# A change to a kernel

A Trainium2 kernel in raw Bass. Each change is traced through the code before it is run; then its result is given, and at the end why.

## The inputs

From the reference program:

~~~python
kernel_name = 'mk_flamingo_gated_d1_seqx_r4_4ac406'
~~~

The reference program's inputs, by name, type and shape:

~~~text
x: float32 [128, 128, 256]
ctx_1024: float32 [128, 128, 256]
fside_Bx16xSxS2_0: float32 [128, 16, 128, 128]
g_xattn: float32 [1]
g_ffn: float32 [1]
L0_xattn_Wq: float32 [256, 256]
L0_xattn_bq: float32 [256]
L0_xattn_Aq: float32 [8, 256]
L0_xattn_Bq: float32 [256, 8]
L0_xattn_Wk: float32 [256, 256]
L0_xattn_bk: float32 [256]
L0_xattn_Ak: float32 [8, 256]
L0_xattn_Bk: float32 [256, 8]
L0_xattn_Wv: float32 [256, 256]
L0_xattn_bv: float32 [256]
L0_xattn_Av: float32 [8, 256]
L0_xattn_Bv: float32 [256, 8]
L0_ffn_Wg: float32 [256, 8]
L0_ffn_bg: float32 [8]
L0_ffn_W1: float32 [8, 256, 256]
L0_ffn_b1: float32 [8, 256]
L0_ffn_W2: float32 [8, 256, 256]
L0_ffn_b2: float32 [8, 256]
~~~

## The kernel

This version passes the check below. Parts that the changes do not touch are left out, as marked.

~~~python
from contextlib import ExitStack
import concourse.bass as bass
from concourse import mybir
F32 = mybir.dt.float32
I32 = mybir.dt.int32
BF16 = mybir.dt.bfloat16
ALU = mybir.AluOpType
ACT = mybir.ActivationFunctionType
AX = mybir.AxisListType
P = 128
N = 128
HID = 256
KC = HID // P
HEADS = 16
D = HID // HEADS
RANK = 8
# ... lines 17 to 20 left out
U = 8
# ... lines 22 to 37 left out
STRIP = 32
STRIPS = P // STRIP
C_ID, C_G, C_BQ, C_BK, C_WG, C_BG, C_IDS = 0, 128, 130, 132, 134, 150, 158
C_FIRST = 166
C_TRI, C_ONE, C_RUN, C_BASE, C_HALF, C_ODD, C_EVEN, C_PART = 166, 294, 422, 454, 486, 487, 488, 489
C_TAKE, C_EB, C_JUMP, C_NEXT, C_ROW, C_ACC, C_LATER, C_END = 492, 524, 532, 549, 566, 567, 607, 608
class At:
    def __init__(self, i, k, width):
        self.i, self.k, self.width = i, k, width
    def slot(self, m):
        return self.k % m
    def n(self, mul=1, add=0):
        v = self.k * mul + add
        return self.i * (self.width * mul) + v
    def per(self, m, mul=1, add=0):
        v = (self.k // m) * mul + add
        return self.i * (self.width // m * mul) + v
    def minus(self, lag):
        return At(self.i, self.k - lag, self.width)
    def reached(self, least):
        return not isinstance(self.i, int) or self.i * self.width + self.k >= least
def run_steps(eng, first, last, width, loop_rounds, body, heads=None, later=0):
    a, b = loop_rounds
    for s in range(first, a * width + later):
        body(0, s)
    with eng.bass.Fori(a, b, engines=bass.OrderedEngineSet([eng.engine]), head_slot=heads) as i:
        for k in range(later, width + later):
# ... lines 65 to 71 stand in the diff
        def sb(name, shape, dt=F32):
# ... lines 73 to 78 stand in the diff
        vacant = sb("vacant", [P, 2 * ROW])
        ident = cst[:, C_ID:C_ID + P]
        tri, ones = sb("tri", [P, P], BF16), sb("ones", [P, P], BF16)
        minus_half = sb("minus_half", [P, 1])
        take = cst[:, C_TAKE:C_TAKE + 32]
        half_rows = [cst[:, C_EVEN:C_EVEN + 1], cst[:, C_ODD:C_ODD + 1]]
        run_on = cst[:, C_RUN:C_RUN + 32]
        add_on = cst[:, C_ACC:C_ACC + 40]
        ebase = cst[:, C_BASE:C_BASE + 32].rearrange("p (j e) -> p j e", e=EXPERTS)
        W = {w: sb(f"w{w}", [P, KC, HID]) for w in "qkv"}
        lora = sb("lora", [STRIP * 3, 2 * HID])
        bq_col, bk_col = cst[:, C_BQ:C_BQ + KC], cst[:, C_BK:C_BK + KC]
        bk_half = sb("bk_half", [P, 2, KC])
        bv_all = sb("bv_all", [P, HID])
        bg_all, g_raw = cst[:, C_BG:C_BG + EXPERTS], cst[:, C_G:C_G + 2]
        wg_sb = cst[:, C_WG:C_WG + KC * EXPERTS].rearrange("p (c e) -> p c e", c=KC)
        tg, tg_gelu = sb("tg", [P, 2]), sb("tg_gelu", [P, 1])
# ... lines 96 to 102 stand in the diff
        V = sb("V", [P, 8, HEADS, CELL])
        PT = sb("PT", [P, 2, HEADS * P])
        OT = sb("OT", [P, HEADS // 4 * P])
# ... lines 106 to 108 left out
        xn2, x2id = x2n[:, :, 0:HID], x2n[:, :, HID]
        ln = x2n[:, :, HID + 1:HID + 9].rearrange("p t (n c) -> p t n c", c=4)
        x2 = sb("x2", [P, 2, HID])
        x2T = sb("x2T", [P, 8, KC, P])
        LT = sb("LT", [P, P])
        wg_pad = sb("wg_pad", [P, KC, CELL])
        st, mv = sb("st", [P, 2, 6]), sb("mv", [P, 2, 2])
# ... lines 116 to 146 left out
        w2_sb = CT[:].rearrange("p s c t -> p s (c t)")
        xgT = sb("xgT", [P, 2, KC, FT])
        hT = sb("hT", [P, 2, KC, FT])
        w1_sb = sb("w1_sb", [P, 4, KC * HID + KC])
        b2_all = sb("b2_all", [P, EXPERTS, HID])
        og = sb("og", [P, 2, HALVES, HID])
        x2g = QT[:]
        inv = sb("inv", [P, 8, HALVES])
# ... lines 155 to 161 stand in the diff
        pos_ps = o_ps[:, 1:HEADS:4, D + 4:D + 4 + EXPERTS]
        cnt_ps = o_ps[:, 2, D + 4:D + 4 + EXPERTS]
        early_ps = o_ps[0:1, 3:8:4, D + 4:D + 4 + EXPERTS]
        row_ps = b_o[0:1, P:3 * P]
        def far(t):
            return isinstance(t.i, int) and 4 <= t.k < EARLY
        def w1_of(t):
            if not far(t):
                return w1_sb[:, t.slot(4)]
            return sc[:, 0, 1026:1540] if t.k == 6 else sc[:, t.k - 4, 0:514]
        def w2_of(t):
            if not far(t):
                return w2_sb[:, t.slot(4)]
            return sc[:, 1, 1026:1538] if t.k == 6 else sc[:, t.k - 4, 514:1026]
        def weights_there(eng, t, landed):
            if far(t):
                eng.wait_ge(far_in[t.k - 4], 32)
            elif t.reached(EARLY) and t.slot(4) < EARLY - 4:
                eng.wait_ge(landed[t.slot(4)], t.per(4, 16))
            else:
                eng.wait_ge(landed[t.slot(4)], t.per(4, 16, 16))
# ... lines 183 to 186 left out
        def y_bank(t):
            return bank[6] if t.slot(2) == 0 else bank[7] if t.reached(EARLY) else bank[4]
        s_w, s_ab = {w: sem(f"s_w{w}") for w in "qkv"}, sem("s_ab")
        s_cst, s_id, s_b, s_warm = (sem(t) for t in ("s_cst", "s_id", "s_b", "s_warm"))
        s_bv, b2_in, b2_ok = sem("s_bv"), sem("b2_in"), sem("b2_ok")
        vacant_ok, vacant_out, tail_out = sem("vacant_ok"), sem("vacant_out"), sem("tail_out")
        s_setp, s_setd, s_seta, s_setg = sem("s_setp"), sem("s_setd"), sem("s_seta"), sem("s_setg")
        s_setb, s_setr, s_ones, s_tri = (sem(t) for t in ("s_setb", "s_setr", "s_ones", "s_tri"))
        x_in = [sem(f"x_in{i}") for i in range(8)]
# ... lines 196 to 204 stand in the diff
        tr_ready, pt_ready = sem("tr_ready"), sem("pt_ready")
        o_ready, y_ok = sem("o_ready"), sem("y_ok")
        ot_ready, ot_evac = sem("ot_ready"), sem("ot_evac")
        rden_ok, x2_ok = sem("rden_ok"), sem("x2_ok")
        x2_out = [sem(f"x2_out{i}") for i in range(8)]
        x2t_ready, x2t_evac = sem("x2t_ready"), sem("x2t_evac")
        l_ok, lmax_ok, best_ok, run_ok, oh_ok, cnt_ok = (
            sem(t) for t in ("l_ok", "lmax_ok", "best_ok", "run_ok", "oh_ok", "cnt_ok"))
        id_ok, xb_ok = sem("id_ok"), sem("xb_ok")
        lt_ready, lt_evac, s_wg = sem("lt_ready"), sem("lt_evac"), sem("s_wg")
        pos_ok, where_ok, slotf_ok, slot_ok = (sem(t) for t in ("pos_ok", "where_ok", "slotf_ok", "slot_ok"))
        s_tab0, s_tab, eb_ok, eb_ready, tab_ok = (
            sem(t) for t in ("s_tab0", "s_tab", "eb_ok", "eb_ready", "tab_ok"))
        w1_in = [sem(f"w1_in{i}") for i in range(4)]
        w2_in = [sem(f"w2_in{i}") for i in range(4)]
        far_in = [sem(f"far_in{i}") for i in range(EARLY - 4)]
        ids_ok, inv_ok, x2g_ok, x2b_ok = (sem(t) for t in ("ids_ok", "inv_ok", "x2g_ok", "x2b_ok"))
        xg_in = [sem(f"xg_in{i}") for i in range(8)]
        gt_ready, gt_evac, h_ready, h_ok, y_ready, og_ok = (
# ... lines 224 to 230 stand in the diff
        LOOP = (2, N // U - 1)
        FIRST, LAST = -6, N + 8
        FLOOP = (1, TILES // FU - 1)
        FFIRST, FLAST = EARLY - 4, TILES + 1
        block = ctx.enter_context(nc.Block())
        def seq(i, k, lag):
            t = At(i, k - lag, U)
            if isinstance(i, int) and not 0 <= i * U + k - lag < N:
                return None
            return t
# ... lines 241 to 265 left out
        def turn_bank(t, q):
            if q < 2 or not isinstance(t.i, int) or t.k < N - 2:
                return b_t[q % 2]
            return b_s[q - 2] if t.k == N - 2 else b_s[4 - q]
        def norms_at(i, k):
            which = [n for n, lag in enumerate((-5, 2)) if seq(i, k, lag)]
            return (which[0], which[-1] + 1) if which else None
        @block.sync
        def _(sp):
            def load(dst, src, done):
# ... lines 276 to 282 stand in the diff
                        sp.wait_ge(k_ready, t.per(2, KC, -3 * KC))
                        sp.nop(nofuse=True)
                        sp.wait_ge(v_ready, t.n(1, -6))
                        sp.nop(nofuse=True)
                    sp.dma_start(CT[:, t.k // 2 % 4], ctx_in[t.per(2)]).then_inc(ctx_inn[t.k // 2 % 4], 16)
                if t:
# ... lines 289 to 297 stand in the diff
                        sp.wait_ge(tr_ready, t.n(4, -12))
                        sp.nop(nofuse=True)
                    if not t.reached(1):
                        sp.wait_ge(s_w["k"], 16)
                    for h in range(0, HEADS, 8):
                        sp.dma_start(sc[:, t.slot(4), h * P:(h + 8) * P],
                                     bias[t.n(), :, h * P:(h + 8) * P]).then_inc(bias_in[t.slot(4)], 16)
                if isinstance(i, int) and k == 2:
# ... lines 306 to 308 left out
                    sp.dma_start(b2_all[:].rearrange("p e h -> p (e h)"), b2.rearrange("(a e) h -> a (e h)", a=1)
                                 .partition_broadcast(P)).then_inc(b2_in, 16)
# ... lines 311 to 320 left out
            def load_weights(t):
                e = sp.value_load(tile_e[0:1, bass.ds(t.n(), 1)], min_val=0, max_val=EXPERTS - 1)
                sp.dma_start(w1_of(t), w1[e]).then_inc(far_in[t.k - 4] if far(t) else w1_in[t.slot(4)], 16)
                sp.dma_start(w2_of(t), w2[e]).then_inc(far_in[t.k - 4] if far(t) else w2_in[t.slot(4)], 16)
# ... lines 325 to 367 left out
        def _(pool):
            nc.gpsimd.memset(minus_half[:], -0.5).then_inc(s_setg, 1)
            nc.gpsimd.memset(x2n[:, :, HID:ROW], 0.0).then_inc(s_setg, 1)
            pool.wait_ge(s_setg, 2)
            def subtract_max(t, h):
                pool.wait_ge(s_used, t.n(4, 2 * h + 2))
# ... lines 374 to 376 left out
            def step(i, k):
                cur = seq(i, k, 0)
# ... lines 379 to 385 left out
                if norms:
                    a, b = norms
                    here, row = At(i, k, U), (k - 2) % 8
                    ahead, done = seq(i, k, -5), seq(i, k, 2)
                    if done and done.reached(8):
                        pool.wait_ge(x2_out[row], done.per(8, 16))
                    if ahead:
                        pool.wait_ge(mv_ok[0], ahead.n(1, 1))
                    if done:
                        pool.wait_ge(mv_ok[1], done.n(1, 1))
                    pool.nop(nofuse=True)
                    nc.gpsimd.tensor_scalar(ve[:, a:b], mv[:, a:b, 1], EPS, None, ALU.add).then_inc(ve_ok, 1)
                    pool.wait_ge(ve_ok, here.n(1, 6))
                    nc.gpsimd.tensor_tensor(ln[:, row, a:b, 0], ve[:, a:b], minus_half.broadcast_to([P, b - a]),
# ... lines 400 to 411 stand in the diff
                    nc.gpsimd.tensor_tensor(x_sb[:, t.slot(8), :], x_sb[:, t.slot(8), :], bv_all[:], ALU.add
                                            ).then_inc(xb_ok, 1)
                t = seq(i, k, 9)
# ... lines 415 to 422 left out
            def scatter(t):
                pool.wait_ge(slot_ok, t.per(4, 1, 1))
                pool.wait_ge(id_ok, t.per(4, 1, 1))
                pool.wait_ge(xn2_ok, t.n(1, 1))
# ... lines 427 to 447 left out
        def _(pe):
            mm = nc.tensor.matmul
# ... lines 450 to 453 left out
            for c in range(KC):
                for n in range(3):
                    rows = slice(STRIP * n, STRIP * n + RANK)
                    ins = mm(bank[SETUP_BANKS[n]][:, c * HID:(c + 1) * HID], lora[rows, c * P:(c + 1) * P],
                             lora[rows, HID:2 * HID], start=True, stop=True, tile_position=(STRIP * n, 0))
                    if c == KC - 1:
                        ins.then_inc(s_setp, 1)
# ... lines 461 to 466 stand in the diff
                    pe.wait_ge(q_evac, t.per(2, 1, 1))
                    pe.wait_ge(k_evac, t.per(2, 1, 1))
                if t.reached(1):
                    pe.wait_ge(s_used, t.n(4))
                for c in range(KC):
                    for j in range(STRIPS):
                        rows = slice(STRIP * j, STRIP * j + STRIP)
                        ins = mm(b_s[j][:, 2 * P * c:2 * P * c + 2 * P], QT[rows, pair, c, P * sq:P * sq + P],
                                 KT[rows, pair, c, sq].rearrange("p e k -> p (e k)"), start=True, stop=True,
                                 tile_position=(STRIP * j, 0))
                        if c == KC - 1:
                            ins.then_inc(s_ready, 1)
            def turn(t, q, lt=None):
# ... lines 480 to 482 left out
                if near_end and q >= 2:
                    if t.k == N - 2:
                        pe.wait_ge(s_used, 4 * (N - 1) + q - 1)
                    elif q == 2:
                        pe.wait_ge(s_used, 4 * N)
                    else:
                        pe.wait_ge(pt_ready, 4 * (N - 2) + 4)
                elif near_end and t.k == N - 1:
                    pe.wait_ge(pt_ready, 4 * (N - 2) + q + 1)
                elif q >= 2 or t.reached(1):
                    pe.wait_ge(pt_ready, t.n(4, q - 1))
                if q == 1 and lt:
                    pe.wait_ge(lt_evac, lt.per(4, 1, 1))
                for h in range(4):
# ... lines 497 to 505 stand in the diff
                    j = h % 4
                    ins = mm(b_x[CELL * j:CELL * j + CELL, P * (h // 4):P * (h // 4) + P],
                             V[:, t.slot(8), h, :], PT[:, t.slot(2), P * h:P * h + P],
                             start=True, stop=True, tile_position=(0, CELL * j))
                ins.then_inc(ot_ready, 1)
            def tile_rows():
                pe.wait_ge(eb_ok, 2)
                for n in range(2):
                    ins = nc.tensor.transpose(row_ps[:, P * n:P * n + P], tile_eb[:, n:n + 1], ident)
                ins.then_inc(eb_ready, 1)
            def project(w, t, moving, ready):
                if not t.reached(1):
                    pe.wait_ge(s_setd, SETUP_W[w])
                for o in range(KC):
                    for c in range(KC):
                        ins = mm(b_s[o][:, 0:2 * P], W[w][:, c, o * P:o * P + P], moving[:, c, :],
# ... lines 522 to 532 stand in the diff
                if gate and gate.slot(4) == 3:
                    if fin:
                        pe.wait_ge(pt_ready, fin.n(4, 4))
                    if not gate.reached(4):
                        pe.wait_ge(s_wg, 2)
                    pe.wait_ge(x2t_evac, gate.n(1, 1))
# ... lines 539 to 544 left out
                if isinstance(i, int) and k == N - 5:
                    pe.wait_ge(eb_ok, 1)
                scored = isinstance(i, int) and k == N
                if scored:
                    turn(prev, 0)
                    turn(prev, 1)
# ... lines 551 to 557 stand in the diff
                elif prev:
                    turn(prev, 0)
                    turn(prev, 1, gate if gate and gate.slot(4) == 3 else None)
                ins = None
                if old:
                    pe.wait_ge(x2_ok, old.n(1, 1))
                elif was_gate:
                    pe.wait_ge(l_ok, was_gate.per(4, 1, 1) if was_gate.slot(4) == 3 else was_gate.per(4))
                if fin:
                    pe.wait_ge(ot_evac, fin.n(1, 1))
                    for g in range(HEADS // 4):
                        ins = nc.tensor.transpose(b_o[:, P * g:P * g + P], OT[:, P * g:P * g + P], ident)
                if gate and gate.slot(4) == 3:
                    pe.wait_ge(lt_evac, gate.per(4, 1, 1))
                    ins = mm(log_ps, LT[:], take, start=True, stop=True)
                if grp and grp.slot(4) == 3:
# ... lines 574 to 576 left out
                    pe.wait_ge(cnt_ok, grp.per(4, 1, 1))
# ... lines 578 to 589 left out
                elif gate or grp:
                    pe.nop(nofuse=True).then_inc(o_ready, 1)
                if isinstance(i, int) and k in (N - 2, N - 1):
                    turn_rows(early[k - N + 2])
                if cur and (qry or ky):
                    pe.wait_ge(s_used, cur.n(4, 2))
# ... lines 596 to 621 stand in the diff
                    first_product(early[0])
                    first_product(early[1])
                if old:
                    pe.wait_ge(xn2_ok, old.n(1, 1))
                    if cur:
                        pe.wait_ge(s_used, cur.n(4, 4))
                    else:
                        pe.wait_ge(s_used, 4 * N)
                        pe.wait_ge(x2t_evac, old.n())
                    for c in range(KC):
# ... lines 632 to 647 stand in the diff
            early = [At(0, k, FU) for k in range(5)]
            def turn_rows(t):
                if t:
                    pe.wait_ge(xg_in[t.slot(8)], t.per(8, 16, 16))
# ... lines 652 to 713 left out
        def _(act):
            for n in range(3):
                act.dma_start(lora[STRIP * n:STRIP * n + RANK, :], lora_in[n]).then_inc(s_ab, 16)
            for w, wt in (("v", wvT), ("q", wqT), ("k", wkT)):
                act.dma_start(W[w][:], wt).then_inc(s_w[w], 16)
            act.wait_ge(s_id, 16)
# ... lines 720 to 732 stand in the diff
                pair = t.k // 2 % 2
                if t.reached(4):
                    act.wait_ge(s_ready, t.n(4, -8))
                for o in range(KC):
                    act.wait_ge(k_ready, t.per(2, KC, o + 1))
                    for e in range(2):
                        ins = nc.scalar.activation(
# ... lines 740 to 751 stand in the diff
                    act.wait_ge(o_ready, t.n())
                nc.scalar.copy(OT[:], b_x[:]).then_inc(ot_evac, 1)
            def probs(t, q):
                act.wait_ge(tr_ready, t.n(4, q + 1))
                if q == 0 and t.reached(2):
                    act.wait_ge(ot_ready, t.n(1, -1))
# ... lines 758 to 764 stand in the diff
                        act.wait_ge(l_ok, gate.per(4))
                    nc.scalar.copy(LT[:], b_lt).then_inc(lt_evac, 1)
                scored = isinstance(i, int) and k == N
                if scored:
                    probs(prev, 0)
                    probs(prev, 1)
                if fin and not (isinstance(i, int) and k == N + 1):
                    copy_output(fin)
                if scored:
                    probs(prev, 2)
                    probs(prev, 3)
                if prev and not scored:
# ... lines 777 to 785 stand in the diff
                    gelu(early[0])
                if isinstance(i, int) and k == N + 2:
# ... lines 788 to 795 stand in the diff
                    act.wait_ge(v_ready, val.n(1, 1))
# ... lines 797 to 819 stand in the diff
                    act.wait_ge(gt_ready, t.n(1, 1))
                    if t.reached(2):
                        act.wait_ge(h_ready, t.n(1, -1))
                    rows = P * halves(t)
                    nc.scalar.copy(xgT[:, t.slot(2), :, 0:rows],
                                   turned_bank(t)[:].rearrange("p (c t) -> p c t", t=FT)[:, :, 0:rows]
                                   ).then_inc(gt_evac, 1)
            def gelu(t):
                if t:
# ... lines 829 to 831 left out
                    for o in range(KC):
                        ins = nc.scalar.activation(hT[:, t.slot(2), o, 0:P * halves(t)],
                                                   h_bank(t)[:, FT * o:FT * o + P * halves(t)], ACT.Gelu,
                                                   bias=w1_of(t)[:, KC * HID + o:KC * HID + o + 1])
# ... lines 836 to 862 left out
        def _(dve):
            def clear():
                for n in range(4):
                    nc.vector.memset(V[:, 2 * n:2 * n + 2, :, D:CELL], 1.0).then_inc(s_ones, 1)
            def scale_biases():
                dve.wait_ge(s_b, 16)
                dve.wait_ge(s_cst, 16)
                dve.wait_ge(s_seta, 1)
                nc.vector.tensor_scalar(bv_all[:], bv_all[:], tg[:, 0:1], None, ALU.mult).then_inc(s_bv, 1)
                nc.vector.tensor_scalar(bq_col, bq_col, D ** -0.5, None, ALU.mult).then_inc(s_setb, 1)
                for e in range(2):
                    nc.vector.tensor_scalar(bk_half[:, e, :], bk_col, half_rows[e], None, ALU.mult).then_inc(s_setb, 1)
            def merge(n, w):
                dve.wait_ge(s_setp, n + 1)
                dve.wait_ge(s_w[w], 16)
                nc.vector.scalar_tensor_tensor(out=W[w][:], in0=bank[SETUP_BANKS[n]][:].rearrange("p (c h) -> p c h", c=KC),
                                               scalar=LORA, in1=W[w][:], op0=ALU.mult, op1=ALU.add).then_inc(s_setd, 1)
            def set_up_routing():
                nc.vector.memset(tally[:], 0.0).then_inc(s_setr, 1)
                nc.vector.tensor_copy(tri[:], cst[:, C_TRI:C_TRI + P]).then_inc(s_tri, 1)
                nc.vector.tensor_copy(ones[:], cst[:, C_ONE:C_ONE + P]).then_inc(s_tri, 1)
# ... lines 884 to 902 left out
            def add_bias(t, q):
                if q == 0:
                    dve.wait_ge(bias_in[t.slot(4)], t.per(4, 32, 32))
                    if t.reached(2):
                        dve.wait_ge(sub_ok, t.n(2, -2))
                dve.wait_ge(s_ready, t.n(4, q + 1))
# ... lines 909 to 914 left out
                ins.then_inc(s_used, 1)
            def stats(t, n):
                if t and n == 0:
                    if t.reached(1):
                        dve.wait_ge(mv_ok[0], t.n())
                    dve.wait_ge(x_in[t.slot(8)], t.per(8, 16, 16))
                    nc.vector.bn_stats(st[:, 0, :], x_sb[:, t.slot(8), :]).then_inc(st_ok[0], 1)
                if t and n == 1:
                    if t.reached(1):
                        dve.wait_ge(mv_ok[1], t.n())
                    dve.wait_ge(x2_ok, t.n(1, 1))
                    nc.vector.bn_stats(st[:, 1, :], x2[:, t.slot(2), :]).then_inc(st_ok[1], 1)
            def aggregate(t, n):
# ... lines 928 to 934 stand in the diff
                g = t.per(4, 1, 1)
                dve.wait_ge(l_ok, g)
                nc.vector.tensor_reduce(lmax[:], L[:], AX.X, ALU.max).then_inc(lmax_ok, 1)
                dve.wait_ge(lmax_ok, g)
                nc.vector.tensor_tensor(best[:], L[:], lmax[:].unsqueeze(2).broadcast_to([P, 4, EXPERTS]),
                                        ALU.is_ge).then_inc(best_ok, 1)
                dve.wait_ge(best_ok, g)
                nc.vector.tensor_tensor_scan(run[:], run_on, best[:].rearrange("p j e -> p (j e)"), 0.0,
                                             ALU.mult, ALU.add).then_inc(run_ok, 1)
# ... lines 944 to 949 left out
                nc.vector.tensor_tensor_scan(SUMS[h], add_on, SEEN[h], 0.0, ALU.mult, ALU.add).then_inc(cnt_ok, 1)
            def list_slots(t):
                g = t.per(4, 1, 1)
                dve.wait_ge(pos_ok, g)
                nc.vector.tensor_tensor(where[:], where[:], OH[t.k // 4 % 2], ALU.mult).then_inc(where_ok, 1)
                dve.wait_ge(where_ok, g)
                nc.vector.tensor_reduce(slot_f[:], where[:], AX.X, ALU.add).then_inc(slotf_ok, 1)
                dve.wait_ge(slotf_ok, g)
# ... lines 958 to 965 stand in the diff
                    pick_experts(grp)
                if was_grp and was_grp.slot(4) == 3:
                    list_slots(was_grp)
                if isinstance(i, int) and k == N - 7:
                    first_ends()
                if isinstance(i, int) and k == N - 6:
# ... lines 972 to 975 left out
                if here.reached(2) and (gate or done or grp):
                    dve.wait_ge(o_ready, here.n(1, -1))
                    if gate and gate.slot(4) == 3:
                        if gate.reached(4):
                            dve.wait_ge(best_ok, gate.per(4))
                        nc.vector.tensor_tensor(L[:], log_ps, bg_all.unsqueeze(1).broadcast_to([P, 4, EXPERTS]),
                                                ALU.add).then_inc(l_ok, 1)
# ... lines 983 to 985 left out
                    if grp and grp.slot(4) == 3:
                        nc.vector.tensor_tensor(where[:], pos_ps, ebase, ALU.add).then_inc(pos_ok, 1)
# ... lines 988 to 991 left out
                    if done:
                        nc.vector.reciprocal(rden[:], o_ps[:, :, D]).then_inc(rden_ok, 1)
                        stats(ahead, 0)
                        dve.wait_ge(rden_ok, done.n(1, 1))
                        y = o_ps[:, :, 0:D]
                        nc.vector.tensor_tensor(y, y, rden[:].unsqueeze(2).broadcast_to([P, HEADS, D]),
                                                ALU.mult).then_inc(y_ok, 1)
                        aggregate(ahead, 0)
                        dve.wait_ge(y_ok, done.n(1, 1))
                        dve.wait_ge(xb_ok, done.n(1, 1))
                        if done.reached(2):
                            dve.wait_ge(xn2_ok, done.n(1, -1))
# ... lines 1004 to 1012 stand in the diff
                dve.wait_ge(s_tab0, 4)
                nc.vector.tensor_copy(terms0[:, 1, EXPERTS:EXPERTS + 1], j256).then_inc(s_tab0, 1)
                nc.vector.tensor_scalar(rest0[:], cnt0[:], (FT - 1) / 2, TO_FT, ALU.subtract, ALU.add).then_inc(s_tab0, 1)
# ... lines 1016 to 1018 left out
                nc.vector.tensor_tensor_scan(end0[:], full0[:], zero16[:, 0:EXPERTS], 0.0, ALU.add, ALU.add
                                             ).then_inc(s_tab0, 1)
                nc.vector.tensor_tensor(jump0[:], cst[:, C_JUMP:C_JUMP + EXPERTS], full0[:], ALU.subtract).then_inc(s_tab0, 1)
            def first_tiles():
# ... lines 1023 to 1032 left out
                nc.vector.tensor_reduce(tile_eb[:], terms0[:], AX.X, ALU.add).then_inc(eb_ok, 1)
            nc.vector.memset(xgT[:, 0, 0, 0:P], 0.0).then_inc(s_warm, 1)
            step(0, FIRST)
            step(0, FIRST + 1)
            step(0, FIRST + 2)
            merge(0, "v")
            dve.wait_ge(s_seta, 1)
# ... lines 1040 to 1049 stand in the diff
            step(0, FIRST + 5)
            set_up_routing()
            run_steps(dve, 0, N + 1, U, (LOOP[0], LOOP[1] - 1), step, {dve.engine: 0}, 2)
            def later_tiles():
# ... lines 1054 to 1056 left out
                nc.vector.tensor_scalar(rest[:], cnt[:], 0.5, TO_FT, ALU.subtract, ALU.add).then_inc(s_tab, 1)
                nc.vector.tensor_tensor(tail_i[:], cnt[0:1, :], cst[0:1, C_EB:C_EB + EXPERTS], ALU.add).then_inc(s_tab, 1)
                nc.vector.tensor_tensor(terms[:, 1, KINDS:KINDS + 1], j256_later, taken[:, 0:1], ALU.add).then_inc(s_tab, 1)
# ... lines 1060 to 1068 left out
                nc.vector.tensor_scalar(part, part, float(P), None, ALU.mult).then_inc(s_tab, 1)
# ... lines 1070 to 1094 left out
                nc.vector.tensor_tensor(terms[:, 1, 0:KINDS], past[:], jump[:], ALU.mult).then_inc(s_tab, 1)
                dve.wait_ge(s_tab, 21)
                nc.vector.tensor_reduce(tile_eb[:], terms[:], AX.X, ALU.add).then_inc(eb_ok, 1)
            def add_up(t):
                if t:
# ... lines 1100 to 1106 left out
                    nc.vector.scalar_tensor_tensor(out=results(t)[:, 0:m].rearrange("p a h -> p (a h)"),
                                                   in0=y_bank(t)[:, 0:HID * m], scalar=tg[:, 1:2],
                                                   in1=x2g[:, t.slot(2), 0:m].rearrange("p a h -> p (a h)"),
                                                   op0=ALU.mult, op1=ALU.add).then_inc(og_ok, 1)
            def read_numbers(t):
                if t:
                    dve.wait_ge(xg_in[t.slot(8)], t.per(8, 16, 16))
                    m = halves(t)
                    nc.vector.tensor_copy(numbers(t)[:, 0:m], xg[:, t.slot(8), 0:m, HID]).then_inc(ids_ok, 1)
                    nc.vector.reciprocal(inv[:, t.slot(8), 0:m], xg[:, t.slot(8), 0:m, HID + 5]).then_inc(inv_ok, 1)
            def residual(t):
                if t:
# ... lines 1119 to 1122 left out
                    for a in range(m):
                        nc.vector.tensor_scalar(x2g[:, t.slot(2), a, :], xg[:, t.slot(8), a, 0:HID],
                                                xg[:, t.slot(8), a, HID + 6:HID + 7], inv[:, t.slot(8), a:a + 1],
                                                ALU.subtract, ALU.mult).then_inc(x2g_ok, HALVES // m)
# ... lines 1127 to 1141 left out
            nc.vector.tensor_scalar(b2_all[:], b2_all[:], tg[:, 1:2], None, ALU.mult).then_inc(b2_ok, 1)
# ... lines 1143 to 1160 left out
def kernel(**inputs):
    import numpy as np
    import concourse.bacc as bacc
    from concourse.bass_utils import run_bass_kernel_spmd
    a = {k: np.ascontiguousarray(v) for k, v in inputs.items()}
    def chunks(m):
        return np.ascontiguousarray(m.reshape(KC, P, -1).transpose(1, 0, 2))
# ... lines 1168 to 1173 stand in the diff
        m = m.reshape(-1, STRIPS, KC, 2, D).transpose(0, 2, 1, 3, 4)
        return np.ascontiguousarray(m.reshape(-1, HID))
    cols, lora = {}, np.zeros((3, RANK, 2 * HID), np.float32)
    for w in "qkv":
        wt, b, bt = a[f"L0_xattn_W{w}"].T, a[f"L0_xattn_b{w}"], a[f"L0_xattn_B{w}"].T
        if w != "v":
            wt, b, bt = strips(wt), np.ascontiguousarray(strips(b).reshape(KC, P).T), strips(bt)
# ... lines 1181 to 1186 left out
    w1 = np.stack([chunks(m).reshape(P, KC * HID) for m in a["L0_ffn_W1"]])
# ... lines 1188 to 1211 left out
    c[:, C_ROW] = np.arange(P) * FT
    turn, place = np.divmod(np.arange(P), FU)
    c[:, C_LATER] = np.where(place < FU - 1, (turn * (FU - 1) + place) * FT, WHOLE * FT + turn * P) - EARLY * FT
    c[:, C_G], c[:, C_G + 1] = a["g_xattn"].reshape(1), a["g_ffn"].reshape(1)
    c[:, C_BQ:C_BQ + KC], c[:, C_BK:C_BK + KC] = cols["q"], cols["k"]
    c[:, C_WG:C_WG + KC * EXPERTS] = chunks(a["L0_ffn_Wg"]).reshape(P, KC * EXPERTS)
    c[:, C_BG:C_BG + EXPERTS] = a["L0_ffn_bg"].reshape(1, EXPERTS)
# ... lines 1219 to 1225 stand in the diff
    out = nc.dram_tensor("out_0", (N, P, HID), F32, kind="ExternalOutput").ap()
    flamingo_block(nc, *aps, out)
    r = run_bass_kernel_spmd(nc, [{f"in_{n}": arrays[n] for n in order}], core_ids=[0])
    return r.results[0]["out_0"]
~~~

## The check

Each version is built for the chip and then run in the instruction-level simulator with its race detector on. The run must end, and the outputs must be finite and agree with the reference within bounds. A version can fail by a data race, a semaphore race, a deadlock, NaN or inf, wrong values, a read of memory that it has not written, or a refusal by the build. The simulator fills memory that was never written with NaN and refuses most reads of bytes that still belong to an earlier tile. The race detector takes semaphore waits and drains, with what follows from them, as order. Queue order serves between TensorE's matmuls and transposes, except in the row-tile case below; on another engine it does not order a compute instruction's write after an earlier compute instruction's read, whatever the distance. It also counts as data races, when nothing orders them, two engines on one PSUM bank and 32-partition quadrant, reads included; two matmuls from different row tiles of one tiling mode into one bank and quadrant; and two Pool instructions in which different Q7 cores both read or both write the same 16 partitions, the cores being counted from each operand's start partition. A wait on an engine's compute instruction covers its earlier compute instructions. Most reads of SBUF or PSUM bytes last written under another tensor's name are refused, padding included.

## Change 1, to the kernel above

~~~diff
--- before.py
+++ after.py
@@ -65,7 +65,7 @@
             body(i, k)
     for s in range(b * width + later, last + 1):
         body(0, s)
-def flamingo_block(nc, x, ctx_in, bias, wqT, wkT, wvT, bv, lora_in,
+def flamingo_block(nc, x, x_turned, ctx_in, bias, wqT, wkT, wvT, bv, lora_in,
                    w1, w2, b2, consts, out):
     ctx = ExitStack()
     with ctx:
@@ -73,6 +73,8 @@
             return ctx.enter_context(nc.sbuf_tensor(name, shape, dt))
         def sem(name):
             return ctx.enter_context(nc.semaphore(name))
+        rs_dram = nc.dram_tensor("rs_dram", (N, P, 1), F32, kind="Internal").ap()
+        rs_rows = rs_dram.rearrange("n p a -> n a p")
         rows_dram = nc.dram_tensor("rows_dram", (DUMMY + FT, ROW), F32, kind="Internal").ap()
         cst = sb("cst", [P, C_END])
         ids8 = cst[:, C_IDS:C_IDS + 8]
@@ -96,7 +98,7 @@
         x_sb = sb("x_sb", [P, 8, HID])
         CT = sb("CT", [P, 4, KC, 2 * P])
         sc = sb("sc", [P, 4, HEADS * P])
-        xn = sb("xn", [P, 2, HID])
+        RS = sb("RS", [P, 2, 2 * P])
         XT = sb("XT", [P, 2, KC, 2 * P])
         QT = sb("QT", [P, 2, KC, 2 * P])
         KT = sb("KT", [P, 2, KC, 2, 2, P])
@@ -155,7 +157,7 @@
         bank = [ctx.enter_context(nc.psum_tensor(f"bank{i}", [P, 512], F32)) for i in range(8)]
         b_s, b_t = bank[0:4], bank[4:6]
         b_x, b_o = bank[6], bank[7]
-        b_v, b_x2 = b_s[2], b_s[3]
+        b_v, b_x2 = b_x[:, 0:HID], b_s[3]
         o_ps = b_o[:].rearrange("p (h c) -> p h c", c=CELL)
         log_ps = o_ps[:, 0:HEADS:4, D + 4:D + 4 + EXPERTS]
         b_lt = b_t[1][:, 0:P]
@@ -196,9 +198,10 @@
         ctx_inn = [sem(f"ctx_in{i}") for i in range(4)]
         bias_in = [sem(f"bias_in{i}") for i in range(4)]
         st_ok, mv_ok = [sem(f"st_ok{i}") for i in range(2)], [sem(f"mv_ok{i}") for i in range(2)]
-        ve_ok, rs_ok, xn_ok, xn2_ok = (sem(t) for t in ("ve_ok", "rs_ok", "xn_ok", "xn2_ok"))
-        shift_ok = [sem(f"shift_ok{i}") for i in range(2)]
-        xt_ready, xt_evac = sem("xt_ready"), sem("xt_evac")
+        ve_ok, rs_ok, shift_ok, xn2_ok = (sem(t) for t in ("ve_ok", "rs_ok", "shift_ok", "xn2_ok"))
+        xT_in = [sem(f"xT_in{i}") for i in range(2)]
+        rs_out, rs_in = sem("rs_out"), [sem(f"rs_in{i}") for i in range(2)]
+        s_setc, scaled_ok = sem("s_setc"), sem("scaled_ok")
         v_ready, v_evac = sem("v_ready"), sem("v_evac")
         q_ready, q_evac, k_ready, k_evac = sem("q_ready"), sem("q_evac"), sem("k_ready"), sem("k_evac")
         s_ready, s_used, sub_ok = sem("s_ready"), sem("s_used"), sem("sub_ok")
@@ -224,7 +227,7 @@
             sem(t) for t in ("gt_ready", "gt_evac", "h_ready", "h_ok", "y_ready", "og_ok"))
         og_out = [sem(f"og_out{i}") for i in range(2)]
         WARM, WARM_MORE = 8, 4
-        SETUP_V, SETUP_W = 2, {"q": 4, "k": 5}
+        SETUP_V, SETUP_W = 2, {"q": 6, "k": 4}
         SETUP_BANKS = 4, 5, 3
         x_seq = x.rearrange("(a n) s h -> n s (a h)", a=1)
         out_rows = out.rearrange("n s h -> (n s) h")
@@ -276,7 +279,23 @@
                 sp.dma_start(dst, src).then_inc(done, 16)
             load(x_sb[:, 0, :], x_seq[0], x_in[0])
             load(cst[:, 0:C_FIRST], consts[:, 0:C_FIRST], s_id)
+            def send_scale(t):
+                sp.wait_ge(rs_ok, t.n(1, 1))
+                sp.nop(nofuse=True)
+                sp.dma_start(rs_dram[t.n()], ln[:, (t.k - 7) % 8, 0, 0:1]).then_inc(rs_out, 16)
+            def spread_scale(t):
+                pair = t.k // 2 % 2
+                if t.reached(4):
+                    sp.wait_ge(scaled_ok, t.per(2, 1, -1))
+                    sp.nop(nofuse=True)
+                sp.wait_ge(rs_out, t.n(16, 16))
+                sp.nop(nofuse=True)
+                tok = P * t.slot(2)
+                sp.dma_start(RS[:, pair, tok:tok + P], rs_rows[t.n()].partition_broadcast(P)).then_inc(rs_in[pair], 16)
             def step(i, k):
+                behind = seq(i, k, -4)
+                if behind and not (isinstance(i, int) and k < 0):
+                    send_scale(behind)
                 t = seq(i, k, -6) if k > FIRST else None
                 if t and t.slot(2) == 0:
                     if t.reached(8):
@@ -289,9 +308,16 @@
                     if t.reached(8):
                         sp.wait_ge(x2_ok, t.n(1, -7))
                         sp.nop(nofuse=True)
-                        sp.wait_ge(xn_ok, t.n(1, -7))
+                    sp.dma_start(x_sb[:, t.slot(8), :], x_seq[t.n()]).then_inc(x_in[t.slot(8)], 16)
+                if behind and behind.slot(2) == 0:
+                    if behind.reached(4):
+                        sp.wait_ge(q_ready, behind.per(2, KC, -KC))
                         sp.nop(nofuse=True)
-                    sp.dma_start(x_sb[:, t.slot(8), :], x_seq[t.n()]).then_inc(x_in[t.slot(8)], 16)
+                    sp.dma_start(XT[:, behind.k // 2 % 2], x_turned[behind.per(2)]).then_inc(xT_in[behind.k // 2 % 2], 16)
+                if behind and isinstance(i, int) and k < 0:
+                    send_scale(behind)
+                if behind:
+                    spread_scale(behind)
                 t = seq(i, k, -3)
                 if t:
                     if t.reached(4):
@@ -400,12 +426,12 @@
                                             ALU.pow).then_inc(rs_ok, 1)
                     pool.wait_ge(rs_ok, here.n(1, 6))
                     pool.nop(nofuse=True)
-                    for n in range(a, b):
-                        nc.gpsimd.tensor_scalar(ln[:, row, n, 1:2], ln[:, row, n, 0:1], mv[:, n, 0:1], -1.0,
-                                                ALU.mult, ALU.mult).then_inc(shift_ok[n], 1)
+                    if done:
+                        nc.gpsimd.tensor_scalar(ln[:, row, 1, 1:2], ln[:, row, 1, 0:1], mv[:, 1, 0:1], -1.0,
+                                                ALU.mult, ALU.mult).then_inc(shift_ok, 1)
                 t = seq(i, k, -3)
                 if t:
-                    pool.wait_ge(xn_ok, t.n(1, 1))
+                    pool.wait_ge(st_ok[0], t.n(1, 1))
                     if not t.reached(1):
                         pool.wait_ge(s_bv, 1)
                     pool.nop(nofuse=True)
@@ -461,6 +487,12 @@
             for n in range(WARM_MORE):
                 mm(bank[7][:, 0:P], xgT[:, 0, 0, 0:P], xgT[:, 0, 0, 0:P], start=True, stop=True)
             pe.wait_ge(s_id, 16)
+            pe.wait_ge(s_cst, 16)
+            pe.wait_ge(s_setd, 3)
+            for c in range(KC):
+                ins = mm(bank[SETUP_BANKS[1]][:, 0:HID], cst[:, C_ONE:C_ONE + P], W["q"][:, c, :],
+                         start=(c == 0), stop=(c == KC - 1))
+            ins.then_inc(s_setc, 1)
             def scores(t):
                 pair, sq = t.k // 2 % 2, t.slot(2)
                 if sq == 0:
@@ -497,9 +529,8 @@
                     o = 512 * q + P * h
                     ins = nc.tensor.transpose(turn_bank(t, q)[:, P * h:P * h + P], sc[:, t.slot(4), o:o + P], ident)
                 ins.then_inc(tr_ready, 1)
-            def values(t, nxt):
+            def values(t):
                 pe.wait_ge(pt_ready, t.n(4, 4))
-                pe.wait_ge(xt_evac, nxt.n() if nxt else N)
                 if not t.reached(1):
                     pe.wait_ge(s_ones, 4)
                 for h in range(HEADS):
@@ -522,11 +553,13 @@
                                  start=(c == 0), stop=(c == KC - 1))
                     ins.then_inc(ready, 1)
             def step(i, k):
-                nxt, val, qry, ky, cur, prev, fin, old, gate, grp = (
-                    seq(i, k, lag) for lag in (-4, -3, -2, -1, 0, 1, 2, 3, 4, 5))
+                val, qry, ky, cur, prev, fin, old, gate, grp = (
+                    seq(i, k, lag) for lag in (-3, -2, -1, 0, 1, 2, 3, 4, 5))
                 was_gate = seq(i, k, 5)
                 if cur:
                     pe.wait_ge(v_evac, val.n() if val else N)
+                    if ky and ky.slot(2) == 0:
+                        pe.wait_ge(scaled_ok, ky.per(2, 1, 1))
                     if gate:
                         pe.wait_ge(x2t_evac, gate.n(1, 1))
                     scores(cur)
@@ -551,7 +584,7 @@
                 if isinstance(i, int) and k in (N - 1, N):
                     pe.wait_ge(gt_evac, k - N + 2)
                 if fin and not (isinstance(i, int) and k == N + 1):
-                    values(fin, nxt)
+                    values(fin)
                 if scored:
                     turn(prev, 2)
                     turn(prev, 3)
@@ -596,26 +629,25 @@
                 if qry and qry.slot(2) == 0:
                     if qry.reached(2):
                         pe.wait_ge(k_evac, qry.per(2))
-                    pe.wait_ge(xt_evac, qry.n(1, 2))
+                    pe.wait_ge(xT_in[qry.k // 2 % 2], qry.per(4, 16, 16))
                     project("q", qry, XT[:, qry.k // 2 % 2], q_ready)
                 if ky and ky.slot(2) == 0:
-                    pe.wait_ge(q_evac, ky.per(2, 1, 1))
+                    if not cur:
+                        pe.wait_ge(scaled_ok, ky.per(2, 1, 1))
                     pe.wait_ge(ctx_inn[ky.k // 2 % 4], ky.per(8, 16, 16))
                     project("k", ky, CT[:, ky.k // 2 % 4], k_ready)
                 if scored:
                     pe.wait_ge(ot_evac, prev.n())
-                    values(prev, None)
+                    values(prev)
                 if val and not val.reached(1):
                     pe.wait_ge(s_setd, SETUP_V)
                 if val:
                     pair, tok = val.k // 2 % 4, P * val.slot(2)
                     pe.wait_ge(ctx_inn[pair], val.per(8, 16, 16))
-                    if cur:
-                        pe.wait_ge(s_used, cur.n(4, 3))
-                    elif val.reached(1):
+                    if not cur and val.reached(1):
                         pe.wait_ge(v_evac, val.n())
                     for c in range(KC):
-                        ins = mm(b_v[:, 0:HID], CT[:, pair, c, tok:tok + P], W["v"][:, c, :],
+                        ins = mm(b_v, CT[:, pair, c, tok:tok + P], W["v"][:, c, :],
                                  start=(c == 0), stop=(c == KC - 1))
                     ins.then_inc(v_ready, 1)
                 if isinstance(i, int) and k == N + 1:
@@ -632,16 +664,6 @@
                         ins = nc.tensor.transpose(b_x2[:, c * P:c * P + P],
                                                   xn2[:, old.slot(8), c * P:c * P + P], ident)
                     ins.then_inc(x2t_ready, 1)
-                if nxt:
-                    pe.wait_ge(xn_ok, nxt.n(1, 1))
-                    if nxt.reached(1):
-                        pe.wait_ge(xt_evac, nxt.n())
-                    if fin:
-                        pe.wait_ge(ot_evac, fin.n(1, 1))
-                    for c in range(KC):
-                        ins = nc.tensor.transpose(b_x[:, c * P:c * P + P],
-                                                  xn[:, nxt.slot(2), c * P:c * P + P], ident)
-                    ins.then_inc(xt_ready, 1)
                 if prev and not scored:
                     turn(prev, 2)
                     turn(prev, 3)
@@ -720,13 +742,11 @@
             nc.scalar.activation(tg[:], g_raw, ACT.Tanh).then_inc(s_seta, 1)
             def queries(t):
                 pair = t.k // 2 % 2
-                if t.reached(4):
-                    act.wait_ge(s_ready, t.n(4, -8))
                 if not t.reached(1):
                     act.wait_ge(s_setb, 3)
+                act.wait_ge(scaled_ok, t.per(2, 1, 1))
                 for o in range(KC):
-                    act.wait_ge(q_ready, t.per(2, KC, o + 1))
-                    ins = nc.scalar.activation(QT[:, pair, o, :], b_s[o][:, 0:2 * P],
+                    ins = nc.scalar.activation(QT[:, pair, o, :], QT[:, pair, o, :],
                                                ACT.Identity, bias=bq_col[:, o:o + 1])
                 ins.then_inc(q_evac, 1)
             def keys(t):
@@ -740,12 +760,13 @@
                             KT[:, pair, o, :, e, :], b_s[o][:, 0:2 * P].rearrange("p (s k) -> p s k", s=2),
                             ACT.Identity, bias=bk_half[:, e, o:o + 1], scale=half_rows[e])
                 ins.then_inc(k_evac, 1)
-            def normalise(t, n, row, rows, dst, done, turned):
-                act.wait_ge(shift_ok[n], t.n(1, 1))
+            def normalise(t):
+                row = t.slot(8)
+                act.wait_ge(shift_ok, t.n(1, 1))
                 if t.reached(2):
-                    act.wait_ge(turned, t.n(1, -1))
-                nc.scalar.activation(dst, rows, ACT.Identity, bias=ln[:, row, n, 1:2],
-                                     scale=ln[:, row, n, 0:1]).then_inc(done, 1)
+                    act.wait_ge(x2t_ready, t.n(1, -1))
+                nc.scalar.activation(xn2[:, row, :], x2[:, t.slot(2), :], ACT.Identity, bias=ln[:, row, 1, 1:2],
+                                     scale=ln[:, row, 1, 0:1]).then_inc(xn2_ok, 1)
             def copy_output(t):
                 act.wait_ge(ot_ready, t.n(1, 1))
                 if t.reached(1):
@@ -758,7 +779,7 @@
                 nc.scalar.activation(PT[:, t.slot(2), 512 * q:512 * q + 512], turn_bank(t, q)[:],
                                      ACT.Exp).then_inc(pt_ready, 1)
             def step(i, k):
-                nxt, val, qry, ky, prev, fin, old, gate = (seq(i, k, lag) for lag in (-4, -3, -2, -1, 1, 2, 3, 4))
+                val, qry, ky, prev, fin, old, gate = (seq(i, k, lag) for lag in (-3, -2, -1, 1, 2, 3, 4))
                 if gate and gate.slot(4) == 3:
                     act.wait_ge(lt_ready, gate.per(4, 1, 1))
                     if gate.reached(4):
@@ -777,9 +798,7 @@
                     probs(prev, 0)
                     probs(prev, 1)
                 if old:
-                    normalise(old, 1, (k - 3) % 8, x2[:, old.slot(2), :], xn2[:, old.slot(8), :], xn2_ok, x2t_ready)
-                if nxt:
-                    normalise(nxt, 0, (k - 3) % 8, x_sb[:, nxt.slot(8), :], xn[:, nxt.slot(2), :], xn_ok, xt_ready)
+                    normalise(old)
                 if scored:
                     copy_output(prev)
                 if isinstance(i, int) and k == N + 1:
@@ -788,8 +807,6 @@
                     copy_rows(early[2])
                 if isinstance(i, int) and k in (N - 2, N - 1):
                     copy_rows(early[k - N + 2])
-                if qry and qry.slot(2) == 0:
-                    queries(qry)
                 if ky and ky.slot(2) == 0:
                     keys(ky)
                 if val:
@@ -797,23 +814,18 @@
                     if val.reached(8):
                         act.wait_ge(ot_ready, val.n(1, -7))
                     nc.scalar.copy(V[:, val.slot(8), :, 0:D],
-                                   b_v[:, 0:HID].rearrange("p (h d) -> p h d", d=D)).then_inc(v_evac, 1)
+                                   b_v.rearrange("p (h d) -> p h d", d=D)).then_inc(v_evac, 1)
                 if old:
                     act.wait_ge(x2t_ready, old.n(1, 1))
                     if old.reached(8):
                         act.wait_ge(lt_ready, old.per(4, 1, -1))
                     nc.scalar.copy(x2T[:, old.slot(8)], b_x2[:, 0:HID].rearrange("p (c t) -> p c t", t=P)
                                    ).then_inc(x2t_evac, 1)
-                if nxt:
-                    pair, tok = nxt.k // 2 % 2, P * nxt.slot(2)
-                    act.wait_ge(xt_ready, nxt.n(1, 1))
-                    if nxt.reached(4):
-                        act.wait_ge(q_ready, nxt.per(2, KC, -KC))
-                    nc.scalar.copy(XT[:, pair, :, tok:tok + P],
-                                   b_x[:, 0:HID].rearrange("p (c t) -> p c t", t=P)).then_inc(xt_evac, 1)
                 if prev and not scored:
                     probs(prev, 2)
                     probs(prev, 3)
+                if qry and qry.slot(2) == 0:
+                    queries(qry)
             early = [At(0, k, FU) for k in range(5)]
             def copy_rows(t):
                 if t:
@@ -928,7 +940,7 @@
                 if t:
                     dve.wait_ge(st_ok[n], t.n(1, 1))
                     if t.reached(1):
-                        dve.wait_ge(shift_ok[n], t.n())
+                        dve.wait_ge(shift_ok if n else ve_ok, t.n())
                     dve.nop(nofuse=True)
                     nc.vector.bn_aggr(mv[:, n, :], st[:, n, :]).then_inc(mv_ok[n], 1)
             def pick_experts(t):
@@ -958,8 +970,16 @@
                 nc.vector.tensor_copy(slot_i[:, t.k // 4 % 2, :], slot_f[:]).then_inc(slot_ok, 1)
                 h = t.slot(8) - 3
                 nc.vector.tensor_scalar(x2id[:, h:h + 4], x2id[:, h:h + 4], float(8 * P), None, ALU.add).then_inc(id_ok, 1)
+            def scale_queries(t):
+                pair = t.k // 2 % 2
+                dve.wait_ge(rs_in[pair], t.per(4, 32, 32))
+                for o in range(KC):
+                    dve.wait_ge(q_ready, t.per(2, KC, o + 1))
+                    ins = nc.vector.tensor_tensor(QT[:, pair, o, :], b_s[o][:, 0:2 * P], RS[:, pair, :], ALU.mult)
+                ins.then_inc(scaled_ok, 1)
             def step(i, k):
                 cur, done, gate, ahead = seq(i, k, 0), seq(i, k, 2), seq(i, k, 4), seq(i, k, -5)
+                qry = seq(i, k, -2)
                 grp, was_grp = seq(i, k, 5), seq(i, k, 6)
                 here = At(i, k, U)
                 if grp and grp.slot(4) == 3:
@@ -1004,9 +1024,13 @@
                         nc.vector.tensor_tensor(x2[:, done.slot(2), :].rearrange("p (h d) -> p h d", d=D), y,
                                                 x_sb[:, done.slot(8), :].rearrange("p (h d) -> p h d", d=D),
                                                 ALU.add).then_inc(x2_ok, 1)
+                        if qry and qry.slot(2) == 0:
+                            scale_queries(qry)
                 if not done:
                     stats(ahead, 0)
                     aggregate(ahead, 0)
+                if qry and qry.slot(2) == 0 and not done:
+                    scale_queries(qry)
                 stats(done, 1)
                 aggregate(done, 1)
             def first_ends():
@@ -1040,10 +1064,14 @@
             dve.wait_ge(s_setd, 1)
             nc.vector.tensor_scalar(W["v"][:], W["v"][:], tg[:, 0:1], None, ALU.mult).then_inc(s_setd, 1)
             merge(1, "q")
-            dve.wait_ge(s_setd, 3)
-            nc.vector.tensor_scalar(W["q"][:], W["q"][:], D ** -0.5, None, ALU.mult).then_inc(s_setd, 1)
             step(0, FIRST + 3)
             merge(2, "k")
+            dve.wait_ge(s_setc, 1)
+            nc.vector.scalar_tensor_tensor(
+                out=W["q"][:], in0=bank[SETUP_BANKS[1]][:, 0:HID].unsqueeze(1).broadcast_to([P, KC, HID]),
+                scalar=-1.0 / HID, in1=W["q"][:], op0=ALU.mult, op1=ALU.add).then_inc(s_setd, 1)
+            dve.wait_ge(s_setd, 5)
+            nc.vector.tensor_scalar(W["q"][:], W["q"][:], D ** -0.5, None, ALU.mult).then_inc(s_setd, 1)
             scale_biases()
             step(0, FIRST + 4)
             clear()
@@ -1168,6 +1196,7 @@
     arrays = {
         "x": a["x"], "bias": np.ascontiguousarray(a["fside_Bx16xSxS2_0"].transpose(0, 2, 1, 3)).reshape(N, P, HEADS * P),
     }
+    arrays["x_turned"] = np.ascontiguousarray(a["x"].reshape(N // 2, 2 * P, KC, P).transpose(0, 3, 2, 1))
     arrays["ctx_in"] = np.ascontiguousarray(
         a["ctx_1024"].reshape(N // 2, 2 * P, KC, P).transpose(0, 3, 2, 1))
     def strips(m):
@@ -1219,7 +1248,7 @@
     c[:, C_IDS:C_IDS + 8] = np.arange(P)[:, None] + P * np.arange(8)[None, :] - 8 * P
     arrays["consts"] = c
     nc = bacc.Bacc("TRN2", target_bir_lowering=False, num_devices=1)
-    order = ["x", "ctx_in", "bias", "wqT", "wkT", "wvT", "bv", "lora_in", "w1", "w2", "b2",
+    order = ["x", "x_turned", "ctx_in", "bias", "wqT", "wkT", "wvT", "bv", "lora_in", "w1", "w2", "b2",
              "consts"]
     aps = [nc.dram_tensor(f"in_{n}", arrays[n].shape, mybir.dt.from_np(arrays[n].dtype), kind="ExternalInput").ap()
            for n in order]
~~~

### Trace

1. The hunks, in order.
 - Signature: new input `x_turned`.
 - New DRAM `rs_dram` (N,P,1), with view `rs_rows`.
 - `xn` [P,2,256] becomes `RS` [P,2,256], the same bytes.
 - `b_v` moves from bank 2 to bank 6 (`b_x[:, 0:HID]`).
 - Semaphores: `xn_ok`, `xt_ready`, `xt_evac` go; `shift_ok` becomes one; `xT_in`, `rs_out`, `rs_in`, `s_setc`, `scaled_ok` come.
 - `SETUP_W` becomes q 6, k 4.
 - SP: `send_scale`, `spread_scale`, the `XT` load; the x load loses a wait.
 - Pool: shift only for n=1; the `bv` add waits on `st_ok[0]`.
 - PE: column sums of `W["q"]` into bank 5; `values` without `xt_evac`; new `scaled_ok` waits; `val` into bank 6; the xn transposes go.
 - ACT: `queries` in place on `QT` at the end of the step; `normalise` only for x2.
 - DVE: `scale_queries`, the `ve_ok` wait in `aggregate`, the centring of Wq.
 - Host: array `x_turned`.

2. Algebra. The old q was W^T((x-mean)*rs)+b. Subtracting from each column of W its mean over h gives W'^T x = W^T(x-mean), and rs per token may multiply afterwards. The matmul with `cst[:, C_ONE:...]` as stationary puts the column sum over both chunks in every partition, provided that block is all ones. Its filling line is left out, but it feeds `ones`. The factor `-1.0 / HID` gives the mean, then D**-0.5 scales, then the bias is added. `RS[p, tok]` holds rs of token tok in every partition, the free axis of q's [feature, token] layout. Host: the transpose (0,3,2,1) gives [P, KC, 2P], as for `ctx_in`. The values agree.

3. Setup counts. `s_setd`: merge v 1, scale v 2, merge q 3, merge k 4, centring 5, scaling 6. q needs 6, k needs 4, v needs 2. Does PE overwrite bank 5 while merge q reads it? No: `pe.wait_ge(s_setd, 3)`. Does DVE overwrite `W["q"]` while PE reads it? No: `dve.wait_ge(s_setc, 1)`. The scale waits for 5. Bank 5 is next used by turns at step 1, after `project("q")` has waited for 6. Operands are legal: fp32 matmul, and a DVE op with one PSUM input.

4. Setup deadlock. PE waits for `s_cst` and `s_setd` 3. DVE reaches 3 after steps -6..-4, merge v and merge q, which need `s_setp` 2, raised before the new waits. SP now blocks at step -4 on `rs_ok` 1 (DVE step -5), at -3 on 2 (DVE -4), at -2 on 3 (DVE -3, before `s_setc`), at -1 on 4 (DVE -2, after `scale_biases`, which needs `s_cst` and `s_b`). Pool's step -3 raises `rs_ok` before its `s_bv` wait. The lines issuing the `s_cst` and `s_b` loads are left out. If SP issued them after step -1 there would be a cycle; no printed line shows that.

5. Scale row. Pool writes ahead t at k=t-5, row (k-2)%8=(t-7)%8; `send_scale` reads `(t.k - 7) % 8`. For t=0 both are 1. It waits for `rs_ok` t+1, the count Pool reaches at k=t-5. Is row 1 rewritten for t=8 (k=3) before DMA 0 has read it? Pool waits there for `mv_ok[1]` of done=1, hence x2(1), scores(1), `q_evac`, `scaled_ok`, `rs_in`, and SP's `rs_out` wait. For general t the done is t+1, whose q pair is the same or later. Ordered. The n=0 shift column is no longer written, but the memset of `x2n[:, :, HID:ROW]` covers the scatter's read.

6. `rs_out` is shared by all sends. Can increments mix? SP waits for 16(t+1) in `spread_scale(t)` before the next send, so one is in flight. That wait is also the completion semaphore the Trainium skill's DMA page demands before a dependent DMA.

7. `rs_in[pair]`: two DMAs of 16 each, and DVE waits for `t.per(4, 32, 32)`: t=0 gives 32, t=4 gives 64. The full sum needs both. The next use of the slot waits for `scaled_ok` p-1 (t=4: 1, so pair 0 was read). No early fill and no overwrite of `RS`.

8. `XT`. For pair p SP waits for `q_ready` KC(p-1), so pairs through p-2 are projected: p=2 waits for 2. PE waits for `xT_in[...]` `qry.per(4, 16, 16)`: pair 0 16, pair 2 32. Correct.

9. Banks 0 and 1. `project("q")` at even k follows `s_used` cur+2 and `k_evac`. DVE reads bank o after `q_ready` o+1. Next writer: scores at k+1, where ky=k+2 has slot 0, so `scaled_ok` `ky.per(2, 1, 1)` stands before `scores(cur)`. For k=-1 there is no cur, and the wait stands before `project("k")`. The last q is at k=N-4; k=N-3 still has ky=N-2, so it is waited for before turns use b_s.

10. `QT` WAR. ACT's old wait `s_ready t.n(4,-8)` is gone and DVE now writes. May scores(2p-3) still be reading the slot? PE's `q_ready` for pair p follows those matmuls in PE order, and the wait covers them. ACT's in-place pass waits for `scaled_ok` and signals `q_evac`, which scores awaits. DVE's rewrite follows ACT's older write through those same scores.

11. Bank 6. `values(fin)` writes it after the step's top wait `v_evac, val.n()`, so the previous v is copied. `val` writes after `ot_evac, fin.n(1,1)` in the same step. With k=0,1 there is no fin and the top wait serves; with k<0 `v_evac, val.n()` serves. At k>=N-3 the top wait is N. ACT's `copy_output` and its copy of `b_v` are gated by `ot_ready` and `v_ready`, and no DVE reader of bank 6 appears in this phase. Bank 2 now carries only scores, so dropping `s_used` cur+3 is sound.

12. Other removed waits. The x_sb reload waits for x2_ok of t-8; x2 follows `xb_ok` and bn_stats, and ACT no longer reads x_sb. Pool's in-place add waits for `st_ok[0]` t+1, after the only earlier reader. `aggregate` n=0 for t waits for `ve_ok` t: Pool's read of variance t-1 was count t, and the mean of n=0 is unread. For n=1 `shift_ok` rises once per done, so t still matches.

13. Steady deadlock, k even. DVE's `scale_queries(k+2)` needs rs_in of k+3, SP step k-1. SP there needs `rs_ok` from Pool k-2 and x2_ok from DVE k-1; its preceding bias load needs PE step k-2's turns. All are earlier than DVE k. `q_ready` at PE k needs `s_used` from DVE k, before the scaling, and o_ready precedes the projection. ACT's `queries` is last in its step, needed by PE only at k+2. In DVE's loop k runs 2..9; qry.k=4..11 keeps parity, and `done` exists. Steps k=-2, 0 take the `not done` branch once. No cycle.

14. Weighing. The riskiest new access is DVE's write of `QT` and read of banks 0/1; `q_ready` and the `scaled_ok` wait before `scores(cur)` close it. The only open point is where the hidden `s_cst` and `s_b` loads sit against SP's new early blocking. No printed line shows a fault, so a pass is forecast.

Verdict before the run: it passes the check (chance of passing: 80 in 100).

### Result

The version passed the check. It also gave the right result on a Trainium2 chip.

## Why change 1 passed

A near version failed with a data race:

~~~text
PsumBankConflict: PSUM bank conflict (core 0): Activation READ(bank6) and the earlier PE WRITE(bank6) both use PSUM bank 6, partitions 0-31, and nothing orders them: the earlier instruction is PE instruction #172 and engine Activation is only synchronized with PE instructions through #170.
Prior Instruction I-3272 :  PE Matmult out=[dt.float32@bank6_set+384:[[512, 128], [1, 128]]] in=[dt.float32@cst_set:[[608, 128], [1, 128]], dt.float32@x2n_set+128:[[2176, 128], [1, 128]]] start_tensor_calc=True stop_tensor_calc=True is_transpose=True tile_size=(128, 128) tile_position=(0, 0)  update:S[x2t_ready]++1
[cut]
~~~

From that version to this one:

~~~diff
--- before.py
+++ after.py
@@ -158,5 +158,5 @@
         b_s, b_t = bank[0:4], bank[4:6]
         b_x, b_o = bank[6], bank[7]
-        b_v = b_x[:, 0:HID]
+        b_v, b_x2 = b_x[:, 0:HID], b_s[3]
         o_ps = b_o[:].rearrange("p (h c) -> p h c", c=CELL)
         log_ps = o_ps[:, 0:HEADS:4, D + 4:D + 4 + EXPERTS]
@@ -168,6 +168,4 @@
         def far(t):
             return isinstance(t.i, int) and 4 <= t.k < EARLY
-        def x2_bank(i, k):
-            return b_s[3][:, 0:HID] if isinstance(i, int) and k >= N - 2 else b_x[:, HID:2 * HID]
         def w1_of(t):
             if not far(t):
@@ -658,11 +656,11 @@
                 if old:
                     pe.wait_ge(xn2_ok, old.n(1, 1))
-                    if isinstance(i, int) and k in (N - 2, N - 1):
+                    if cur:
                         pe.wait_ge(s_used, cur.n(4, 4))
-                    elif not cur:
+                    else:
                         pe.wait_ge(s_used, 4 * N)
                         pe.wait_ge(x2t_evac, old.n())
                     for c in range(KC):
-                        ins = nc.tensor.transpose(x2_bank(i, k)[:, c * P:c * P + P],
+                        ins = nc.tensor.transpose(b_x2[:, c * P:c * P + P],
                                                   xn2[:, old.slot(8), c * P:c * P + P], ident)
                     ins.then_inc(x2t_ready, 1)
@@ -822,5 +820,5 @@
                     if old.reached(8):
                         act.wait_ge(lt_ready, old.per(4, 1, -1))
-                    nc.scalar.copy(x2T[:, old.slot(8)], x2_bank(i, k).rearrange("p (c t) -> p c t", t=P)
+                    nc.scalar.copy(x2T[:, old.slot(8)], b_x2[:, 0:HID].rearrange("p (c t) -> p c t", t=P)
                                    ).then_inc(x2t_evac, 1)
                 if prev and not scored:
~~~

The tightest place is bank 6, where `b_v` now sits. In one step PE runs the value matmuls (`v_ready`), then the x2 transposes (`x2t_ready`), and ACT copies `b_v` after `act.wait_ge(v_ready, val.n(1, 1))`, which does not cover those transposes. `b_v, b_x2 = b_x[:, 0:HID], b_s[3]` sends the transposes to bank 3. The next matmul into bank 6 then comes behind `pe.wait_ge(v_evac, val.n() if val else N)` at the next step's top.

The near version had `x2_bank` return `b_x[:, HID:2 * HID]` before `k >= N - 2`. Its message names the PE transpose at `bank6_set+384`, which is column 256 + 128, the `c` = 1 transpose. ACT is synchronized only through #170 while the write is #172. The ACT read is likely the copy of `b_v` into `V`: #170 would be the last value matmul, and the two transposes follow. Disjoint columns did not help. The deciding rule is the check's and the message's, and the Trainium skill's PSUM page states it too: guard by bank × quadrant, not by address.

Bank 3 has its own guards: `pe.wait_ge(s_used, cur.n(4, 4))` before the transposes and `pe.wait_ge(x2t_evac, gate.n(1, 1))` before `scores(cur)`. The near version on a chip: not run.

The trace in hindsight. The forecast was right. Step 11 decided it, with its top wait on `v_evac`, but it never set the x2 transposes beside the `b_v` copy, nor said that `b_x2` stays in bank 3.

Step 11 is false in "Bank 2 now carries only scores": `turn_bank` returns `b_s[4 - q]` for t.k = N - 1, so q = 2 uses `b_s[2]`. That turn waits for `s_used` 4 * N, so the finding holds. Its "At k>=N-3 the top wait is N" is too wide: the wait stands under `if cur:`, so it runs only for k = N - 3 to N - 1. The one at N - 3 already covers the last copy of `b_v`, so that finding holds as well.

Step 2 rested on the unprinted filling of `C_ONE`, and step 4 on the unprinted `s_cst` and `s_b` loads. The pass settles both for this version: the values agree and the setup does not deadlock.

To carry over. When a change moves a matmul output into another PSUM bank, list every PE write that follows in that step, and check that each one sharing bank and quadrant waits for the engine copying the output out, or is covered by that engine's own wait before the copy, even at disjoint columns.
